# A change to a kernel

A Trainium2 kernel in raw Bass. Each change is traced through the code before it is run; then its result is given, and at the end why.

## The inputs

From the reference program:

~~~python
kernel_name = 'mk_adaln_d1_jaxref_r4_bd4b18'
~~~

The reference program's inputs, by name, type and shape:

~~~text
L0_attn_x: float32 [8, 1024, 256]
L0_attn_A: float32 [256, 256]
L0_attn_B: float32 [256, 256]
L0_attn_C: float32 [256, 256]
L0_attn_gamma: float32 [256]
L0_attn_beta: float32 [256]
L0_ffn_wf: float32 [256, 256]
L0_ffn_uf: float32 [256, 256]
L0_ffn_bf: float32 [256]
L0_ffn_wi: float32 [256, 256]
L0_ffn_ui: float32 [256, 256]
L0_ffn_bi: float32 [256]
L0_ffn_wc: float32 [256, 256]
L0_ffn_uc: float32 [256, 256]
L0_ffn_bc: float32 [256]
L0_ffn_wo: float32 [256, 256]
L0_ffn_uo: float32 [256, 256]
L0_ffn_bo: float32 [256]
L0_ffn_in_c: float32 [256]
L0_c: float32 [8, 256]
L0_wmod: float32 [256, 1536]
~~~

## The kernel

This version passes the check below. Parts that the changes do not touch are left out, as marked.

~~~python
import concourse.bass as bass
from concourse import mybir
from contextlib import ExitStack
class At:
    def __init__(self, i, c):
        self.i, self.c = i, c
    def lin(self, k, c0=0):
        c = k * self.c + c0
        return c if isinstance(self.i, int) else self.i * (2 * k) + c
    def half(self, k, back, c0=0):
        c = k * ((self.c - back) // 2) + c0
        return c if isinstance(self.i, int) else self.i * k + c
def adaln_kernel(nc, x, A, B, C, gamma, beta, wf, uf, bf, wi, ui, bi, wc, uc, bc, wo, uo, bo, in_c, cond, wmod, out):
# ... lines 14 to 19 left out
    P = 128
    NB, S, D = x.shape
    K = P // NB
    L = S // K
    H = D // P
    SKIP = 8
    PAIRS = L // 2
    SP0 = SKIP // 2
    RP1 = PAIRS - SP0
    W = 2 * D
    GROUP = 8
    NG = PAIRS // GROUP
    GC = 2 * GROUP * K
# ... lines 33 to 35 left out
    G0 = GROUP + 2
    O0 = 2 * GROUP + 2
    UNITS2 = O0 + PAIRS + 1
    TAIL = G0 + PAIRS
# ... lines 40 to 42 left out
    JOBS = {1: ["C", "wf"], 2: ["wi"], 3: ["wc", "uf"], 4: ["ui"], 5: ["uc", "wo"], 6: ["uo"]}
    x_v = x.rearrange("b (k t) d -> (b k) (t d)", k=K)
    out_v = out.rearrange("b (k t) d -> (b k) (t d)", k=K)
    wmod_v = wmod.rearrange("(k p) n -> p k n", p=P)
    h_park = nc.dram_tensor("h_park", [PAIRS, P, W], f32, kind="Internal").ap()
    ctx = ExitStack()
    with ctx:
        def sb(name, shape, dt=f32):
            return ctx.enter_context(nc.sbuf_tensor(name, shape, dt))
        def sem(name):
            return ctx.enter_context(nc.semaphore(name))
        ident = sb("ident", [P, P])
        ones = sb("ones", [P, 1])
# ... lines 56 to 69 stand in the diff
        sbt = sb("sbt", [P, D])
        gbT = sb("gbT", [P, H, NB])
        bias = sb("bias", [P, 4, H])
        c0 = sb("c0", [P, H])
        c0hi = sb("c0hi", [P, H], f32r)
        c0lo = sb("c0lo", [P, H], f32r)
        state = sb("state", [P, PAIRS * W])
        hi = sb("hi", [P, 2, H, NB, GC], f32r)
        lo = sb("lo", [P, 2, H, NB, GC], f32r)
# ... lines 79 to 89 stand in the diff
        gi = sb("gi", [P, H, GC])
        gg = sb("gg", [P, H, GC])
        cst = sb("cst", [P, H, GC])
# ... lines 93 to 98 stand in the diff
        ve = sb("ve", [P, 2])
        rstd = sb("rstd", [P, 2])
        rstdb = sb("rstdb", [P, 2])
        cnt = sb("cnt", [P, 1])
        miss = sb("miss", [1, 1])
        again = sb("again", [1, 1], i32)
        NAMES = ["B", "A", "C", "wf", "wi", "wc", "uf", "ui", "uc", "wo", "uo"]
        at = RAW * W
        raw = {n: state[:, at + i * W:at + (i + 1) * W].rearrange("p (m d) -> p m d", m=H) for i, n in enumerate(NAMES)}
        at += len(NAMES) * W
        wm = [state[:, at + 2 * j * W:at + 2 * (j + 1) * W].rearrange("p (k n) -> p k n", k=H) for j in range(3)]
        at += 6 * W
# ... lines 111 to 117 left out
        at += W
# ... lines 119 to 124 left out
        psR, psC, psT, psF, psI, psG, psW, psO = (bank(n) for n in (
            "psR", "psC", "psT", "psF", "psI", "psG", "psW", "psO"))
        psB = psW
        BANK = dict(zip(NAMES, (psI, psG, psI, psG, psI, psG, psO, psI, psG, psO, psI)))
        def place(name):
# ... lines 130 to 140 stand in the diff
            return two(u, psO, psI)
        def outb_of(u):
            return two(u, outb, h2tok)
        q_ident = sem("q_ident")
        q_table = sem("q_table")
        q_w = {n: sem("q_w_" + n) for n in NAMES}
        q_wm = [sem(f"q_wm{j}") for j in range(3)]
        q_cond = sem("q_cond")
        q_affine = sem("q_affine")
        q_bias = sem("q_bias")
        q_wT = sem("q_wT")
        q_whi = sem("q_whi")
        q_wlo = sem("q_wlo")
# ... lines 154 to 156 left out
        q_scT = sem("q_scT")
        q_mod = sem("q_mod")
        q_tab = sem("q_tab")
        q_tables = sem("q_tables")
        a_x = [sem(f"a_xin{i}") for i in range(2)]
        a_stats = sem("a_stats")
        a_mv = sem("a_mv")
        a_ve = sem("a_ve")
        a_rstd = sem("a_rstd")
        a_tmp = sem("a_tmp")
        a_h = sem("a_h")
# ... lines 168 to 173 stand in the diff
        a_pre = sem("a_pre")
        a_tanh = sem("a_tanh")
        a_end = sem("a_end")
        s_x = [sem(f"s_xin{i}") for i in range(2)]
        s_h = [sem(f"s_hin{i}") for i in range(2)]
# ... lines 179 to 184 stand in the diff
        s_stA = sem("s_stA")
        s_mvA = sem("s_mvA")
        s_veA = sem("s_veA")
        s_rA = sem("s_rA")
        s_tmpA = sem("s_tmpA")
        s_xg = sem("s_xg")
        s_x1 = sem("s_x1")
# ... lines 192 to 210 left out
        s_u = sem("s_u")
        s_W = sem("s_W")
        s_ws = sem("s_ws")
        s_ot = sem("s_ot")
        s_ob = sem("s_ob")
        s_TO = sem("s_TO")
        s_fin = sem("s_fin")
        s_out = [sem(f"s_out{i}") for i in range(2)]
        k_diff = sem("k_diff")
        k_sum = sem("k_sum")
# ... lines 221 to 228 stand in the diff
        r_over = sem("r_over")
        r_next = sem("r_next")
        def ranges(cuts, end):
            return list(zip(cuts, cuts[1:] + [end]))
        RUNS1 = ranges([*range(max(JOBS) + 3), RP1, RP1 + 1, RP1 + 2, RP1 + 3, RP1 + 4, RP1 + 5, RP1 + 6], UNITS1)
        cuts = {0, 1, 2, 3, 4, PAIRS, PAIRS + 1, O0 + 1, O0 + 2, UNITS2 - 1}
        for g in range(NG + 1):
            cuts |= {G0 + GROUP * g, G0 + GROUP * g + 1, G0 + GROUP * g - 1}
        RUNS2 = ranges(sorted(c for c in cuts if c < UNITS2 and c != G0 - 1), UNITS2)
# ... lines 238 to 250 left out
        def has(ref, first, n):
            return first <= ref < first + n
# ... lines 253 to 256 left out
        def row(v, k, off=0, n=W):
            return state[:, bass.ds(v * W + off, n)] if not isinstance(v, int) else state[:, v * W + off:v * W + off + n]
# ... lines 259 to 277 left out
        def _(sp):
            def loads():
                weights = dict(zip(("A", "B", "C", "wf", "wi", "wc", "uf", "ui", "uc", "wo", "uo"),
                                   (A, B, C, wf, wi, wc, uf, ui, uc, wo, uo)))
                for n, name in enumerate(NAMES):
# ... lines 283 to 286 left out
                    if name == "C":
                        for dst, src in ((gamma_b, gamma), (beta_b, beta)):
                            sp.dma_start(dst, src.rearrange("(o n) -> o n", o=1).broadcast_to([P, D])).then_inc(q_affine, 16)
                for j, src in enumerate((bf, bi, bc, bo)):
                    sp.dma_start(bias[:, j, :], src.rearrange("(m p) -> p m", p=P), allow_slow_non_contiguous=True).then_inc(q_bias, 16)
                sp.dma_start(c0[:, :], in_c.rearrange("(m p) -> p m", p=P), allow_slow_non_contiguous=True).then_inc(q_bias, 16)
            def unit1(v, ref):
                if has(ref, 0, PAIRS):
                    if ref >= 2:
                        sp.wait_ge(a_h, v.lin(2, -2))
                    p = pair1(v, ref, 0)
                    sp.dma_start(xin[:, ref % 2, :], x_v[:, bass.ds(p * W, W)]).then_inc(a_x[ref % 2], 16)
                if has(ref, 2, PAIRS):
                    sp.wait_ge(a_h, v.lin(2, -2))
                    p = pair1(v, ref, 2)
                    sp.dma_start(h_park[bass.ds(p, 1), :, :].rearrange("o p w -> p (o w)"),
                                 htok[:, ref % 2, :]).then_inc(a_park[ref % 2], 16)
                if ref == 1:
                    loads()
            def unit2(v, ref):
                if has(ref, 0, PAIRS):
                    if ref >= 2:
                        sp.wait_ge(s_x1, v.lin(2, -2))
                    sp.dma_start(xin[:, ref % 2, :], x_v[:, bass.ds(v.lin(W), W)]).then_inc(s_x[ref % 2], 16)
                    sp.dma_start(htok[:, ref % 2, :],
                                 h_park[bass.ds(v.lin(1), 1), :, :].rearrange("o p w -> p (o w)")).then_inc(s_h[ref % 2], 16)
                if has(ref, O0 + 1, PAIRS):
                    sp.wait_ge(s_fin, v.lin(1, -O0))
                    sp.dma_start(out_v[:, bass.ds(v.lin(W, -(O0 + 1) * W), W)], outb_of(ref - 1)[:, :]).then_inc(s_out[(ref - O0 - 1) % 2], 16)
            left = sp.alloc_register("rounds_sp")
            sp.reg_mov(left, K)
            with sp.Fori(0, left) as r:
                sp.dma_start(cn, cond).then_inc(q_cond, 16)
                sp.dma_start(wm[0], wmod_v[:, :, 0:W]).then_inc(q_wm[0], 16)
                walk(sp, RUNS1, unit1)
                sp.wait_ge(a_park[0], 16 * (PAIRS // 2))
                sp.wait_ge(a_park[1], 16 * (PAIRS // 2))
                sp.wait_ge(a_T, PAIRS)
                walk(sp, RUNS2, unit2)
                sp.wait_ge(s_out[0], 16 * (PAIRS // 2))
                sp.wait_ge(s_out[1], 16 * (PAIRS // 2))
                sp.wait_ge(k_flag, 1)
                sp.reg_mov(left, sp.value_load(again[0:1, 0:1], min_val=0, max_val=K))
                sp.wait_ge(r_over, r * 4 + 4)
                apart(sp)
                for s in per_round:
                    sp.sem_clear(s)
                sp.sem_inc(r_next, 1)
        @block.gpsimd
        def _(pool):
# ... lines 337 to 345 left out
            def unit1(v, ref):
                if has(ref, 1, PAIRS):
                    pool.wait_ge(a_mv, v.lin(2))
# ... lines 349 to 355 stand in the diff
                    pool.tensor_tensor(gi[:, :, :], gi[:, :, :], gg[:, :, :], ALU.mult).then_inc(s_ig, 1)
                if has(ref, 1, PAIRS):
                    pool.wait_ge(s_x[(ref - 1) % 2], v.half(16, 1, 16))
                    xg = xin[:, (ref - 1) % 2, :].rearrange("p (t d) -> p t d", t=2)
                    pool.tensor_tensor(xg, xg, gab[:, :].rearrange("p (o d) -> p o d", o=1).broadcast_to([P, 2, D]),
                                       ALU.add).then_inc(s_xg, 1)
                    pool.wait_ge(s_mvA, v.lin(2))
                    pool.tensor_tensor(ve[:, :], mv[:, :, 1], epst[:, :], ALU.add).then_inc(s_veA, 1)
                    pool.wait_ge(s_veA, v.lin(1))
                    pool.tensor_tensor(rstd[:, :], ve[:, :], mhalf[:, :], ALU.pow).then_inc(s_rA, 1)
                    pool.wait_ge(s_mvB, v.lin(2))
                    pool.wait_ge(s_rA, v.lin(1))
# ... lines 368 to 373 stand in the diff
                        o4 = ow_of(ref)[:, m * GC:(m + 1) * GC].rearrange("p (t b k) -> p t b k", t=2, b=NB)
                        g4 = gbT[:, m:m + 1, :].rearrange("p o (b k) -> p o b k", k=1).broadcast_to([P, 2, NB, K])
                        pool.tensor_tensor(o4, o4, g4, ALU.mult).then_inc(s_ob, 1)
            def body():
                walk(pool, RUNS1, unit1)
                pool.wait_ge(q_tables, 1)
# ... lines 380 to 382 left out
        def _(act):
            act.wait_ge(q_ident, 6)
            act.activation(cnt[:, :], ones[:, :], ACT.Sigmoid).then_inc(q_table, 1)
# ... lines 386 to 392 stand in the diff
                act.wait_ge(q_cond, 16)
                act.activation(csig, cn, ACT.Sigmoid).then_inc(q_sig, 1)
                weight("B")
                weight("A")
            def tanhs(sem_in, sem_out, v, tt, back, apart):
                if not apart:
                    act.wait_ge(sem_in, v.lin(4, -4 * back + 2 * tt + H))
                    act.activation(hs[:, tt, :, :], pre[:, :].rearrange("p (m n) -> p m n", m=H), ACT.Tanh).then_inc(sem_out, H)
                    return
                for m in range(H):
                    act.wait_ge(sem_in, v.lin(4, -4 * back + 2 * tt + m + 1))
                    act.activation(hs[:, tt, m, :], pre[:, m * P:(m + 1) * P], ACT.Tanh).then_inc(sem_out, 1)
            def unit1(v, ref):
                rec = has(ref, R1LAG, RP1)
                if rec:
                    tanhs(a_pre, a_tanh, v, 0, R1LAG, True)
                if has(ref, 2, PAIRS):
# ... lines 410 to 416 stand in the diff
                    act.wait_ge(a_B, v.lin(1, -2))
# ... lines 418 to 426 stand in the diff
                if has(ref, 2, PAIRS):
                    act.wait_ge(s_T, v.lin(1, -1))
                    for m in range(H):
                        act.activation(ring(hi, v, ref, 2, m), tposed(m), ACT.Copy).then_inc(s_hi, 1)
                if has(ref, O0, PAIRS) and pos(ref) == 0:
                    act.wait_ge(s_U, (ref - O0) // GROUP + 1)
                    if ref > O0:
                        act.wait_ge(s_ws, 2 * (ref - O0))
                    for m in range(H):
# ... lines 436 to 442 stand in the diff
                if has(ref, G0, PAIRS):
                    if ref > G0:
                        act.wait_ge(s_c, v.lin(1, -G0))
                    for n, (dst, src, fn, s) in enumerate(((gf, psF, ACT.Sigmoid, s_f), (gi, psI, ACT.Sigmoid, s_i),
                                                           (gg, psG, ACT.Tanh, s_g))):
                        act.wait_ge(s_gate, v.lin(3, -3 * G0 + n + 1))
                        for m in range(H):
                            act.activation(dst[:, m, :], src[:, m * GC:(m + 1) * GC], fn,
# ... lines 451 to 458 left out
        def _(dve):
            dve.wait_ge(q_ident, 6)
            n_tab = [0]
            def tab(ins):
                n_tab[0] += 1
                ins.then_inc(q_tab, 1)
            def tabs_done():
                dve.wait_ge(q_tab, n_tab[0])
            def prepare():
                dve.wait_ge(q_sig, 1)
                dve.tensor_tensor(csig, cn, csig, ALU.mult).then_inc(q_silu, 1)
                dve.wait_ge(q_scTp, 1)
                dve.tensor_copy(scT, psR[:, 0:H * NB].rearrange("p (k b) -> p k b", k=H)).then_inc(q_scT, 1)
# ... lines 472 to 480 stand in the diff
                tab(dve.tensor_scalar(cb1[:, :], psF[:, 0:D], 1.0, None, ALU.add))
                gbp = psR[:, D:D + H * NB].rearrange("p (k b) -> p k b", k=H)
                for src, up, down in ((psO[:, 0:D], ga, gmag), (gbp, gs, gm)):
                    tab(dve.tensor_scalar(up, src, 0.25, None, ALU.max))
                    tab(dve.tensor_scalar(down, src, -0.25, None, ALU.min))
                tabs_done()
                for src, up, down in ((psO[:, 0:D], ga, gmag), (gbp, gs, gm)):
                    tab(dve.scalar_tensor_tensor(up, src, 0.0, up, ALU.is_ge, ALU.mult))
                    tab(dve.scalar_tensor_tensor(down, src, 0.0, down, ALU.is_lt, ALU.mult))
                tabs_done()
                tab(dve.tensor_tensor(ga, ga, gmag, ALU.add))
                tab(dve.tensor_tensor(gbT[:, :, :], gs, gm, ALU.add))
# ... lines 493 to 497 left out
            def initial():
# ... lines 499 to 501 left out
                dve.tensor_tensor(c0lo[:, :], c0[:, :], c0hi[:, :].bitcast(f32), ALU.subtract).then_inc(q_tables, 1)
            def weight(name):
                if name in whi:
                    dve.wait_ge(q_whi, NAMES.index(name) + 1)
                    dve.tensor_tensor(wlo[name][:, :, :], BANK[name][:, :].rearrange("p (k d) -> p k d", k=H),
                                      whi[name][:, :, :].bitcast(f32), ALU.subtract).then_inc(q_wlo, 1)
            def adds(sem_in, sem_out, v, tt, back, p, apart):
                if not apart:
                    dve.wait_ge(sem_in, v.lin(4, -4 * back + 2 * tt + H))
                    xb = row(p, 1).rearrange("p (m t n) -> p m t n", m=H, t=2)[:, :, tt, :]
                    dve.tensor_tensor(pre[:, :].rearrange("p (m n) -> p m n", m=H),
                                      psR[:, 0:D].rearrange("p (m n) -> p m n", m=H), xb, ALU.add).then_inc(sem_out, H)
                    return
                for m in range(H):
                    dve.wait_ge(sem_in, v.lin(4, -4 * back + 2 * tt + m + 1))
                    xb = row(p, 1, m * 2 * P + tt * P, P)
                    dve.tensor_tensor(pre[:, m * P:(m + 1) * P], (psR, psF)[m][:, 0:P], xb, ALU.add).then_inc(sem_out, 1)
            def halfw(t, tt):
                return t[:, tt * D:(tt + 1) * D]
            def stats(src, s_in, s_out, v, back, dst):
                for tt in range(2):
                    dve.bn_stats(st[:, tt, :], halfw(src, tt)).then_inc(s_in, 1)
                dve.wait_ge(s_in, v.lin(2, -2 * back + 2))
                apart(dve)
                for tt in range(2):
                    dve.bn_aggr(dst[:, tt, :], st[:, tt, :]).then_inc(s_out, 1)
            def unit1(v, ref):
                rec, norm = has(ref, R1LAG, RP1), has(ref, 1, PAIRS)
                src, dst = xin[:, (ref - 1) % 2, :], htok[:, (ref - 1) % 2, :]
                if rec:
                    dve.wait_ge(a_xb, v.lin(1, 1 - R1LAG))
# ... lines 533 to 538 stand in the diff
                    if ref >= 3:
                        dve.wait_ge(a_T, v.lin(1, -2))
# ... lines 541 to 556 stand in the diff
                        dve.wait_ge(a_mv, v.lin(2))
                    apart(dve)
                    for tt in range(2):
                        dve.bn_stats(st[:, tt, :], halfw(xin[:, ref % 2, :], tt)).then_inc(a_stats, 1)
                if ref == 2:
                    tables()
                for name in JOBS.get(ref - 1, []):
                    weight(name)
                if ref == max(JOBS):
                    initial()
            def unit2(v, ref):
                rec, post, outp = has(ref, 0, PAIRS), has(ref, 1, PAIRS), has(ref, O0, PAIRS)
                bk = (ref - 1) % 2
                if rec:
                    adds(s_r, s_pre, v, 0, 0, v.lin(1), ref < G0)
                if has(ref, G0 + 1, PAIRS):
                    dve.wait_ge(s_fc, v.lin(1, -G0))
                    dve.wait_ge(s_ig, v.lin(1, -G0))
                    dve.tensor_tensor(cst[:, :, :], gf[:, :, :], gi[:, :, :], ALU.add).then_inc(s_c, 1)
                if post:
                    dve.wait_ge(s_C, v.lin(1))
                    dve.wait_ge(s_h[bk], v.half(16, 1, 16))
                    if ref >= 2:
                        dve.wait_ge(s_h2, v.lin(2, -2))
                    dve.tensor_tensor(y, psC[:, :], htok[:, bk, :], ALU.add).then_inc(s_y, 1)
# ... lines 582 to 593 left out
                if post:
# ... lines 595 to 600 left out
                    for tt in range(2):
                        dve.wait_ge(s_tmpA, v.lin(2, -1 + tt))
                        dve.scalar_tensor_tensor(row(v.lin(1, -1), 1, tt * D, D), halfw(y, tt), rstd[:, tt:tt + 1],
                                                 halfw(xin[:, bk, :], tt), ALU.mult, ALU.add).then_inc(s_x1, 1)
                if rec:
                    adds(s_r, s_pre, v, 1, 0, v.lin(1), ref < G0)
                    if ref == SP0 - 1:
                        dve.wait_ge(s_tanh, 4 * SP0)
                        dve.tensor_copy(h_skip[:, :].rearrange("p (m n) -> p m n", m=H), hs[:, 1, :, :]).then_inc(s_skip, 1)
# ... lines 610 to 613 left out
                if outp:
                    dve.wait_ge(s_W, v.lin(1, -O0 + 1))
                    if pos(ref) == 0:
                        dve.wait_ge(s_u, 2 * ((ref - O0) // GROUP + 1))
                    if ref > O0:
                        dve.wait_ge(s_TO, v.lin(1, -O0 if ref < TAIL else -O0 - 1))
                    p = v.lin(1, -O0 - GROUP * ((ref - O0) // GROUP))
                    for m in range(H):
                        dve.tensor_tensor(
                            ow_of(ref)[:, m * GC:(m + 1) * GC].rearrange("p (t b k) -> p b t k", t=2, b=NB),
                            psW_of(ref)[:, m * GC:(m + 1) * GC].rearrange("p (b t k) -> p b t k", b=NB, t=2),
                            uvec[:, m:m + 1, bass.ds(p * (2 * K), 2 * K)].rearrange("p o (t k) -> p o t k", t=2)
                            .broadcast_to([P, NB, 2, K]),
                            ALU.add).then_inc(s_ws, 1)
                if has(ref, O0 + 1, PAIRS):
                    dve.wait_ge(s_TO, v.lin(1, -O0))
                    back = O0 + 2 if ref - 1 < TAIL else O0 + 3
                    if ref >= back:
                        dve.wait_ge(s_out[(ref - back) % 2], v.half(16, back, 16))
                    dve.tensor_tensor(outb_of(ref - 1)[:, :], psO_of(ref - 1)[:, :], row(v.lin(1, -O0 - 1), 1), ALU.add).then_inc(s_fin, 1)
                if post:
                    dve.wait_ge(s_mvB, v.lin(2))
                    for tt in range(2):
                        dve.scalar_tensor_tensor(halfw(y, tt), row(v.lin(1, -1), 1, tt * D, D), mvb[:, tt, 0:1], cb1[:, :],
                                                 ALU.subtract, ALU.mult).then_inc(s_tmpB, 1)
                    dve.wait_ge(s_rB, v.lin(1))
                    if ref >= 2:
                        dve.wait_ge(s_T, v.lin(1, -1))
                    for tt in range(2):
                        dve.wait_ge(s_tmpB, v.lin(2, -1 + tt))
                        dve.scalar_tensor_tensor(h2tok[:, tt * D:(tt + 1) * D], halfw(y, tt), rstdb[:, tt:tt + 1], sbt[:, :],
                                                 ALU.mult, ALU.add).then_inc(s_h2, 1)
                if has(ref, G0, PAIRS):
                    dve.wait_ge(s_f, v.lin(2, -2 * G0 + 2))
                    if pos(ref) == 0:
                        prev = c0[:, :].rearrange("p (m o) -> p m o", o=1).broadcast_to([P, H, GC])
                    else:
                        prev = cst[:, :, :]
                    dve.tensor_tensor(gf[:, :, :], gf[:, :, :], prev, ALU.mult).then_inc(s_fc, 1)
                if ref == PAIRS + 1:
# ... lines 654 to 660 stand in the diff
                    dve.wait_ge(k_diff, 3)
                    dve.reduce_sum(cnt[:, :], pre[:, :], AX.X).then_inc(k_diff, 1)
                if ref == PAIRS + 3 + GROUP - 2:
                    dve.wait_ge(k_sum, 1)
                    dve.tensor_scalar(miss[:, :], psR[0:1, 0:1], P * D - 0.5, float(K), ALU.is_lt, ALU.mult).then_inc(k_diff, 1)
                    dve.wait_ge(k_diff, 5)
                    dve.tensor_copy(again[:, :], miss[:, :]).then_inc(k_flag, 1)
            def body():
                n_tab[0] = 0
                prepare()
                dve.tensor_copy(hs[:, 1, :, :], h_skip[:, :].rearrange("p (m n) -> p m n", m=H)).then_inc(a_end, 1)
                walk(dve, RUNS1, unit1)
                dve.wait_ge(a_tanh, 4 * RP1)
                dve.tensor_copy(h_end[:, :].rearrange("p (m n) -> p m n", m=H), hs[:, 1, :, :]).then_inc(a_end, 1)
                dve.wait_ge(a_end, 2)
                to = hs[:, 1, :, :].rearrange("p m (b k) -> p (m b) k", b=NB)
                dve.tensor_copy(to[:, :, 1:K], h_end[:, :].rearrange("p (m k) -> p m k", k=K)[:, :, 0:K - 1]).then_inc(a_end, 1)
                dve.memset(to[:, :, 0:1], 0.0).then_inc(a_end, 1)
                dve.wait_ge(a_xb, PAIRS)
# ... lines 680 to 682 left out
        def _(pe):
            pe.wait_ge(q_ident, 6)
            def table(j, ps):
                pe.wait_ge(q_wm[j], 16)
                for k in range(H):
                    last = pe.matmul(ps[:, :], scE[:, k, :, :].rearrange("p b n -> p (b n)"), wm[j][:, k, :],
                                     start=(k == 0), stop=(k == H - 1))
                last.then_inc(q_mod, 1)
            def weight(name):
                pe.wait_ge(q_w[name], 16)
                n, last, split = place(name)
                if last is None and BANK[name] is psO:
                    pe.wait_ge(q_tab, 14)
                if last is not None:
                    pe.wait_ge(q_whi, last + 1)
                    if split:
                        pe.wait_ge(q_wlo, split)
                for k in range(H):
                    for m in range(H):
                        ins = pe.transpose(BANK[name][:, k * D + m * P:k * D + (m + 1) * P],
                                           raw[name][:, m, k * P:(k + 1) * P], ident[:, :])
                ins.then_inc(q_wT, 1)
            def prepare():
                pe.wait_ge(q_silu, 1)
                for k in range(H):
                    last = pe.transpose(psR[:, k * NB:(k + 1) * NB], csig[:, k * P:(k + 1) * P], ident[0:NB, 0:NB])
# ... lines 709 to 713 left out
            def tables():
                table(1, psO)
                table(2, psF)
                for m in range(H):
                    for k in range(H):
                        last = pe.matmul(psR[:, D + m * NB:D + (m + 1) * NB], wm[2][:, k, D + m * P:D + (m + 1) * P],
                                         scT[:, k, :], start=(k == 0), stop=(k == H - 1))
                last.then_inc(q_mod, 1)
            def recur(sem_in, sem_free, sem_out, v, tt, back, first, apart):
                for k in range(H):
                    if not first:
                        pe.wait_ge(sem_in, v.lin(4, -4 * back + 2 * tt - 1 + k))
                    for m in range(H):
                        if k == 0 and m == 1 and apart and not first:
                            pe.wait_ge(sem_free, v.lin(4, -4 * back + 2 * tt))
# ... lines 729 to 736 left out
            def unit1(v, ref):
                rec = has(ref, R1LAG, RP1)
                if rec:
                    if ref == R1LAG:
                        pe.wait_ge(a_end, 1)
                        pe.wait_ge(q_whi, 2)
                    recur(a_tanh, a_pre, a_r, v, 0, R1LAG, ref == R1LAG, True)
                if has(ref, 2, PAIRS):
# ... lines 745 to 750 stand in the diff
                                                htok[:, ref % 2, tt * D + m * P:tt * D + (m + 1) * P], ident[:, :])
                    last.then_inc(a_T, 1)
# ... lines 753 to 766 stand in the diff
                if rec:
                    recur(a_tanh, a_pre, a_r, v, 1, R1LAG, False, True)
                times_b(1)
                if ref == 0:
                    tables()
                for name in JOBS.get(ref, []):
                    weight(name)
            def split3(ps, name, xhi, xlo, start, stop):
                n = 0
                for m in range(H):
                    for k in range(H):
                        for w, xx in ((whi, xhi), (whi, xlo), (wlo, xhi)):
                            n += 1
                            last = pe.matmul(ps[:, m * GC:(m + 1) * GC], w[name][:, k, m * P:(m + 1) * P], xx(k),
                                             start=(start and n == 1), stop=(stop and n == 6 * H), skip_group_check=True)
                return last
# ... lines 783 to 792 stand in the diff
                        return
                    if n == 0 and pos(ref) == 0:
                        pe.wait_ge(s_hi, 2 * GROUP * (g + 1))
                        pe.wait_ge(s_lo, 2 * GROUP * (g + 1))
                    if ref > G0:
                        pe.wait_ge((s_f, s_i, s_g)[n], v.lin(2, -2 * G0))
                    split3((psF, psI, psG)[n], ("wf", "wi", "wc")[n],
                           lambda k: hi[:, g % 2, k, bass.ds(b, 1), :].rearrange("p o n -> p (o n)"),
                           lambda k: lo[:, g % 2, k, bass.ds(b, 1), :].rearrange("p o n -> p (o n)"), True, False)
                def gate_c(n):
                    if not gates:
                        return
                    if pos(ref) == 0:
                        xhi, xlo = (lambda k: c0hi[:, k:k + 1].broadcast_to([P, GC])), (lambda k: c0lo[:, k:k + 1].broadcast_to([P, GC]))
                    else:
                        xhi, xlo = (lambda k: chi[:, k, :]), (lambda k: clo[:, k, :])
                        if n == 0:
                            pe.wait_ge(s_chi, v.lin(1, -G0 - g))
                            pe.wait_ge(s_clo, v.lin(1, -G0 - g))
                    split3((psF, psI, psG)[n], ("uf", "ui", "uc")[n], xhi, xlo, False, True).then_inc(s_gate, 1)
                if rec:
                    if ref == 0:
# ... lines 815 to 823 stand in the diff
                    elif ref > O0:
                        pe.wait_ge(s_ws, v.lin(2, -2 * O0 if ref < TAIL else -2 * O0 - 2))
                    og = (ref - O0) // GROUP
                    p = v.lin(1, -O0 - GROUP * og)
                    split3(psW_of(ref), "wo", lambda k: hi[:, og % 2, k, :, bass.ds(p * (2 * K), 2 * K)],
                           lambda k: lo[:, og % 2, k, :, bass.ds(p * (2 * K), 2 * K)], True, True).then_inc(s_W, 1)
                if has(ref, 2, PAIRS):
# ... lines 831 to 834 left out
                    for tt in range(2):
                        for m in range(H):
                            last = pe.transpose(psT[:, m * 2 * P + tt * P:m * 2 * P + (tt + 1) * P],
                                                h2tok[:, tt * D + m * P:tt * D + (m + 1) * P], ident[:, :])
                    last.then_inc(s_T, 1)
                if has(ref, O0 + 1, PAIRS):
                    pe.wait_ge(s_ob, v.lin(2, -2 * O0))
                    if ref == TAIL + 1:
                        pe.wait_ge(s_i, 2 * PAIRS)
                    elif ref > O0 + 1:
                        pe.wait_ge(s_fin, v.lin(1, -O0 - 1 if ref - 1 < TAIL else -O0 - 2))
                    for tt in range(2):
                        for m in range(H):
                            last = pe.transpose(psO_of(ref - 1)[:, tt * D + m * P:tt * D + (m + 1) * P],
                                                ow_of(ref - 1)[:, m * GC + tt * P:m * GC + (tt + 1) * P], ident[:, :])
                    last.then_inc(s_TO, 1)
                if has(ref, O0, PAIRS) and pos(ref) == 0:
                    pe.wait_ge(s_c, ref - G0)
                    pe.wait_ge(s_y, min(ref, PAIRS))
                    for m in range(H):
                        for k in range(H):
                            last = pe.matmul(psC[:, m * GC:(m + 1) * GC], uoT[:, k, m * P:(m + 1) * P], cst[:, k, :],
                                             start=(k == 0), stop=(k == H - 1))
                    last.then_inc(s_U, 1)
                gate_x(0)
                if rec:
                    recur(s_tanh, s_pre, s_r, v, 1, 0, False, ref < G0)
                if ref == PAIRS + 2:
                    pe.wait_ge(k_diff, 4)
                    pe.matmul(psR[0:1, 0:1], cnt[:, :], ones[:, :], start=True, stop=True).then_inc(k_sum, 1)
                gate_x(1)
                gate_x(2)
                if rec:
                    if ref >= 1:
# ... lines 869 to 875 stand in the diff
            def body():
# ... lines 877 to 883 stand in the diff
_INS = ["L0_attn_x", "L0_attn_A", "L0_attn_B", "L0_attn_C", "L0_attn_gamma", "L0_attn_beta",
        "L0_ffn_wf", "L0_ffn_uf", "L0_ffn_bf", "L0_ffn_wi", "L0_ffn_ui", "L0_ffn_bi", "L0_ffn_wc", "L0_ffn_uc",
        "L0_ffn_bc", "L0_ffn_wo", "L0_ffn_uo", "L0_ffn_bo", "L0_ffn_in_c", "L0_c", "L0_wmod"]
# ... lines 887 to 902 left out
~~~

## The check

Each version is built for the chip and then run in the instruction-level simulator with its race detector on. The run must end, and the outputs must be finite and agree with the reference within bounds. A version can fail by a data race, a semaphore race, a deadlock, NaN or inf, wrong values, a read of memory that it has not written, or a refusal by the build. The simulator fills memory that was never written with NaN and refuses most reads of bytes that still belong to an earlier tile. The race detector takes semaphore waits and drains, with what follows from them, as order. Queue order serves between TensorE's matmuls and transposes, except in the row-tile case below; on another engine it does not order a compute instruction's write after an earlier compute instruction's read, whatever the distance. It also counts as data races, when nothing orders them, two engines on one PSUM bank and 32-partition quadrant, reads included; two matmuls from different row tiles of one tiling mode into one bank and quadrant; and two Pool instructions in which different Q7 cores both read or both write the same 16 partitions, the cores being counted from each operand's start partition. A wait on an engine's compute instruction covers its earlier compute instructions. Most reads of SBUF or PSUM bytes last written under another tensor's name are refused, padding included.

## Change 1, to the kernel above

~~~diff
--- before.py
+++ after.py
@@ -56,14 +56,10 @@
         mhalf = sb("mhalf", [P, 2])
         epst = sb("epst", [P, 2])
         AT = sb("AT", [P, H, D])
-        BT = sb("BT", [P, H, D])
-        CT = sb("CT", [P, H, D])
         uoT = sb("uoT", [P, H, D])
-        SPLIT = ["wf", "wi", "wc", "uf", "ui", "uc", "wo"]
+        SPLIT = ["C", "wf", "wi", "wc", "uf", "ui", "uc", "wo"]
         whi = {n: sb(n + "T_hi", [P, H, D], f32r) for n in SPLIT}
         wlo = {n: sb(n + "T_lo", [P, H, D], f32r) for n in SPLIT}
-        ca1 = sb("ca1", [P, D])
-        sa = sb("sa", [P, D])
         gag = sb("gag", [P, D])
         gab = sb("gab", [P, D])
         cb1 = sb("cb1", [P, D])
@@ -79,11 +75,12 @@
         xin = sb("xin", [P, 2, W])
         htok = sb("htok", [P, 2, W])
         h2tok = sb("h2tok", [P, W])
-        hT = sb("hT", [P, 2, W])
-        y = hT[:, 0, :]
+        y = sb("y", [P, W])[:, :]
         outb = sb("outb", [P, W])
         pre = sb("pre", [P, D])
         hs = sb("hs", [P, 2, H, P])
+        hs_hi = sb("hs_hi", [P, 2, H, P], f32r)
+        hs_lo = sb("hs_lo", [P, 2, H, P], f32r)
         h_skip = sb("h_skip", [P, D])
         h_end = sb("h_end", [P, D])
         gf = sb("gf", [P, H, GC])
@@ -93,6 +90,9 @@
         chi = sb("chi", [P, H, GC], f32r)
         clo = sb("clo", [P, H, GC], f32r)
         uvec = sb("uvec", [P, H, GC])
+        whi["B"], wlo["B"] = chi, clo
+        ca1, sa = uvec[:, 0, :], uvec[:, 1, :]
+        hmT_hi, hmT_lo = (r[:, 0, 0, 0:4, :].rearrange("p (i c) n -> p i (c n)", i=2) for r in (hi, lo))
         st = sb("st", [P, 2, 6])
         mv = sb("mv", [P, 2, 2])
         mvb = sb("mvb", [P, 2, 2])
@@ -130,11 +130,11 @@
             n = NAMES.index(name)
             before = [x for x in range(n) if BANK[NAMES[x]] is BANK[name]]
             last = before[-1] if before else None
-            return n, last, sum(x in SPLIT for x in NAMES[:last + 1]) if before else 0
+            return n, last, sum(x in whi for x in NAMES[:last + 1]) if before else 0
         def two(u, one, other):
             return other if u >= TAIL and u % 2 == TAIL % 2 else one
         def ow_of(u):
-            return two(u, hT[:, 1, :], y)
+            return two(u, xin[:, 0, :], y)
         def psW_of(u):
             return two(u, psW, psF)
         def psO_of(u):
@@ -168,6 +168,8 @@
         a_park = [sem(f"a_park{i}") for i in range(2)]
         a_T = sem("a_T")
         a_hT = sem("a_hT")
+        a_hl = sem("a_hl")
+        a_sc = sem("a_sc")
         a_B = sem("a_B")
         a_xb = sem("a_xb")
         a_r = sem("a_r")
@@ -179,6 +181,8 @@
         s_r = sem("s_r")
         s_pre = sem("s_pre")
         s_tanh = sem("s_tanh")
+        s_hsh = sem("s_hsh")
+        s_hsl = sem("s_hsl")
         s_skip = sem("s_skip")
         s_C = sem("s_C")
         s_y = sem("s_y")
@@ -221,8 +225,8 @@
         k_flag = sem("k_flag")
         s_apart = sem("s_apart")
         per_round = [*q_w.values(), *q_wm, q_cond, q_affine, q_bias, q_wT, q_whi, q_wlo, q_sig, q_silu, q_scTp,
-                     q_scT, q_mod, q_tab, q_tables, *a_x, a_stats, a_mv, a_ve, a_rstd, a_tmp, a_h, *a_park, a_T, a_hT, a_B, a_xb, a_r, a_pre,
-                     a_tanh, a_end, *s_x, *s_h, s_r, s_pre, s_tanh, s_skip, s_C, s_y, s_stA, s_mvA, s_veA, s_rA,
+                     q_scT, q_mod, q_tab, q_tables, *a_x, a_stats, a_mv, a_ve, a_rstd, a_tmp, a_h, *a_park, a_T, a_hT, a_hl, a_sc, a_B, a_xb, a_r, a_pre,
+                     a_tanh, a_end, *s_x, *s_h, s_r, s_pre, s_tanh, s_hsh, s_hsl, s_skip, s_C, s_y, s_stA, s_mvA, s_veA, s_rA,
                      s_tmpA, s_xg, s_x1, s_stB, s_mvB, s_veB, s_rB, s_tmpB, s_h2, s_T, s_hi, s_lo, s_gate, s_f,
                      s_i, s_g, s_fc, s_ig, s_c, s_chi, s_clo, s_U, s_u, s_W, s_ws, s_ot, s_ob, s_TO, s_fin,
                      *s_out, k_diff, k_sum, k_flag, s_apart]
@@ -349,7 +353,19 @@
                     pool.tensor_tensor(ve[:, :], mv[:, :, 1], epst[:, :], ALU.add).then_inc(a_ve, 1)
                     pool.wait_ge(a_ve, v.lin(1))
                     pool.tensor_tensor(rstd[:, :], ve[:, :], mhalf[:, :], ALU.pow).then_inc(a_rstd, 1)
+                    if ref == 1:
+                        pool.wait_ge(q_tab, 2)
+                    pool.wait_ge(a_sc, v.lin(2))
+                    h = htok[:, (ref - 1) % 2, :].rearrange("p (t d) -> p t d", t=2)
+                    pool.tensor_tensor(h, h, sa.rearrange("p (o d) -> p o d", o=1).broadcast_to([P, 2, D]),
+                                       ALU.add).then_inc(a_h, 2)
+            def state_low(v, tt):
+                pool.wait_ge(s_hsh, v.lin(2, tt + 1))
+                pool.tensor_tensor(hs_lo[:, tt, :, :], hs[:, tt, :, :], hs_hi[:, tt, :, :].bitcast(f32),
+                                   ALU.subtract).then_inc(s_hsl, 1)
             def unit2(v, ref):
+                if has(ref, 0, PAIRS):
+                    state_low(v, 0)
                 if has(ref, G0 + 1, PAIRS):
                     pool.wait_ge(s_i, v.lin(2, -2 * G0))
                     pool.wait_ge(s_g, v.lin(2, -2 * G0))
@@ -368,6 +384,8 @@
                     pool.tensor_tensor(ve[:, :], mvb[:, :, 1], epst[:, :], ALU.add).then_inc(s_veB, 1)
                     pool.wait_ge(s_veB, v.lin(1))
                     pool.tensor_tensor(rstdb[:, :], ve[:, :], mhalf[:, :], ALU.pow).then_inc(s_rB, 1)
+                if has(ref, 0, PAIRS):
+                    state_low(v, 1)
                 if has(ref, O0, PAIRS):
                     pool.wait_ge(s_ot, v.lin(1, -O0 + 1))
                     for m in range(H):
@@ -386,7 +404,7 @@
             act.wait_ge(q_table, 1)
             def weight(name):
                 act.wait_ge(q_wT, NAMES.index(name) + 1)
-                dst = {"A": AT, "B": BT, "C": CT, "uo": uoT}.get(name)
+                dst = {"A": AT, "uo": uoT}.get(name)
                 dst = whi[name] if dst is None else dst
                 act.activation(dst[:, :, :], BANK[name][:, :].rearrange("p (k d) -> p k d", k=H), ACT.Copy).then_inc(q_whi, 1)
             def prepare():
@@ -410,7 +428,13 @@
                     act.wait_ge(a_T, v.lin(1, -1))
                     if ref >= 4:
                         act.wait_ge(a_B, v.lin(1, -3))
-                    act.activation(hT[:, ref % 2, :], psT[:, :], ACT.Copy).then_inc(a_hT, 1)
+                    act.activation(hmT_hi[:, ref % 2, :], psT[:, :], ACT.Copy).then_inc(a_hT, 1)
+                if has(ref, 1, PAIRS):
+                    act.wait_ge(a_rstd, v.lin(1))
+                    for tt in range(2):
+                        act.wait_ge(a_tmp, v.lin(2, tt - 1))
+                        h = htok[:, (ref - 1) % 2, tt * D:(tt + 1) * D]
+                        act.activation(h, h, ACT.Copy, scale=rstd[:, tt:tt + 1]).then_inc(a_sc, 1)
                 if rec:
                     tanhs(a_pre, a_tanh, v, 1, R1LAG, True)
                 if has(ref, 3, PAIRS):
@@ -418,9 +442,17 @@
                     act.activation(row(pair1(v, ref, 3), 1), psB[:, :], ACT.Copy).then_inc(a_xb, 1)
                 for name in JOBS.get(ref, []):
                     weight(name)
+            def state_of(v, ref, tt):
+                if ref > 0:
+                    act.wait_ge(s_hsl, v.lin(2, tt - 1))
+                tanhs(s_pre, s_tanh, v, tt, 0, ref < G0)
+                act.wait_ge(s_tanh, v.lin(4, 2 * tt + 2))
+                if ref > 0:
+                    act.wait_ge(s_C, v.lin(1))
+                act.activation(hs_hi[:, tt, :, :], hs[:, tt, :, :], ACT.Copy).then_inc(s_hsh, 1)
             def unit2(v, ref):
                 if has(ref, 0, PAIRS):
-                    tanhs(s_pre, s_tanh, v, 0, 0, ref < G0)
+                    state_of(v, ref, 0)
                 if has(ref, G0 + 1, PAIRS) and pos(ref - 1) < GROUP - 1:
                     act.wait_ge(s_c, v.lin(1, -G0))
                     act.activation(chi[:, :, :], cst[:, :, :], ACT.Copy).then_inc(s_chi, 1)
@@ -436,7 +468,7 @@
                         act.activation(uvec[:, m, :], psC[:, m * GC:(m + 1) * GC], ACT.Identity,
                                        bias=bias[:, 3, m:m + 1]).then_inc(s_u, 1)
                 if has(ref, 0, PAIRS):
-                    tanhs(s_pre, s_tanh, v, 1, 0, ref < G0)
+                    state_of(v, ref, 1)
                 if has(ref, O0, PAIRS):
                     act.wait_ge(s_ws, v.lin(2, -2 * O0 + 2))
                     act.activation(ow_of(ref), ow_of(ref), ACT.Tanh).then_inc(s_ot, 1)
@@ -472,9 +504,10 @@
                 dve.tensor_copy(scE, psR[:, 0:H * NB].rearrange("p (k b o) -> p k b o", k=H, o=1)
                                 .broadcast_to([P, H, NB, K])).then_inc(q_scT, 1)
                 dve.wait_ge(q_mod, 1)
-                tab(dve.tensor_scalar(ca1[:, :], psC[:, D:W], 1.0, None, ALU.add))
-                tab(dve.tensor_copy(sa[:, :], psC[:, 0:D]))
+                tab(dve.tensor_scalar(ca1, psC[:, D:W], 1.0, None, ALU.add))
+                tab(dve.tensor_copy(sa, psC[:, 0:D]))
                 tabs_done()
+                weight("B")
             def tables():
                 dve.wait_ge(q_mod, 4)
                 tab(dve.tensor_copy(sbt[:, :], psO[:, D:W]))
@@ -533,6 +566,8 @@
                     adds(a_r, a_pre, v, 0, R1LAG, v.lin(1), True)
                 if norm:
                     dve.wait_ge(a_stats, v.lin(2))
+                    if ref >= 2:
+                        dve.wait_ge(a_ve, v.lin(1, -1))
                     apart(dve)
                     for tt in range(2):
                         dve.bn_aggr(mv[:, tt, :], st[:, tt, :]).then_inc(a_mv, 1)
@@ -541,16 +576,14 @@
                         dve.wait_ge(a_park[(ref - 1) % 2], v.half(16, 1))
                     for tt in range(2):
                         dve.wait_ge(a_mv, v.lin(2, tt - 1))
-                        dve.scalar_tensor_tensor(halfw(dst, tt), halfw(src, tt), mv[:, tt, 0:1], ca1[:, :],
+                        dve.scalar_tensor_tensor(halfw(dst, tt), halfw(src, tt), mv[:, tt, 0:1], ca1,
                                                  ALU.subtract, ALU.mult).then_inc(a_tmp, 1)
                 if rec:
                     adds(a_r, a_pre, v, 1, R1LAG, v.lin(1), True)
-                if norm:
-                    dve.wait_ge(a_rstd, v.lin(1))
-                    for tt in range(2):
-                        dve.wait_ge(a_tmp, v.lin(2, tt - 1))
-                        dve.scalar_tensor_tensor(halfw(dst, tt), halfw(dst, tt), rstd[:, tt:tt + 1], sa[:, :],
-                                                 ALU.mult, ALU.add).then_inc(a_h, 1)
+                if has(ref, 2, PAIRS):
+                    dve.wait_ge(a_hT, v.lin(1, -1))
+                    dve.tensor_tensor(hmT_lo[:, ref % 2, :], psT[:, :], hmT_hi[:, ref % 2, :].bitcast(f32),
+                                      ALU.subtract).then_inc(a_hl, 1)
                 if has(ref, 0, PAIRS):
                     dve.wait_ge(a_x[ref % 2], v.half(16, 0, 16))
                     if norm:
@@ -654,7 +687,7 @@
                     dve.tensor_tensor(pre[:, :].rearrange("p (m n) -> p m n", m=H), hs[:, 1, :, :],
                                       h_end[:, :].rearrange("p (m n) -> p m n", m=H), ALU.subtract).then_inc(k_diff, 1)
                     dve.wait_ge(k_diff, 1)
-                    near = hT[:, 0, 0:D]
+                    near = y[:, 0:D]
                     dve.tensor_scalar(near, pre[:, :], -TOL, None, ALU.is_ge).then_inc(k_diff, 1)
                     dve.wait_ge(k_diff, 2)
                     dve.scalar_tensor_tensor(pre[:, :], pre[:, :], TOL, near, ALU.is_le, ALU.mult).then_inc(k_diff, 1)
@@ -745,6 +778,7 @@
                     pe.wait_ge(a_h, v.lin(2, -2))
                     if ref >= 3:
                         pe.wait_ge(a_hT, v.lin(1, -2))
+                        pe.wait_ge(a_hl, v.lin(1, -2))
                     for tt in range(2):
                         for m in range(H):
                             last = pe.transpose(psT[:, m * 2 * P + tt * P:m * 2 * P + (tt + 1) * P],
@@ -753,14 +787,20 @@
                 def times_b(m):
                     if not has(ref, 3, PAIRS):
                         return
+                    if ref == 3 and m == 0:
+                        pe.wait_ge(q_whi, 1)
+                        pe.wait_ge(q_wlo, 1)
                     if m == 0:
                         pe.wait_ge(a_hT, v.lin(1, -2))
+                        pe.wait_ge(a_hl, v.lin(1, -2))
                         if ref >= 4:
                             pe.wait_ge(a_xb, v.lin(1, -3))
-                    h = hT[:, (ref - 3) % 2, :].rearrange("p (k n) -> p k n", k=H)
+                    n = 0
                     for k in range(H):
-                        last = pe.matmul(psB[:, m * 2 * P:(m + 1) * 2 * P], BT[:, k, m * P:(m + 1) * P], h[:, k, :],
-                                         start=(k == 0), stop=(k == H - 1))
+                        for w, h in ((whi, hmT_hi), (whi, hmT_lo), (wlo, hmT_hi)):
+                            n += 1
+                            last = pe.matmul(psB[:, m * 2 * P:(m + 1) * 2 * P], w["B"][:, k, m * P:(m + 1) * P],
+                                             h[:, (ref - 3) % 2, k * 2 * P:(k + 1) * 2 * P], start=(n == 1), stop=(n == 3 * H))
                     if m == H - 1:
                         last.then_inc(a_B, 1)
                 times_b(0)
@@ -783,10 +823,15 @@
             def unit2(v, ref):
                 rec, gates = has(ref, 0, PAIRS), has(ref, G0, PAIRS)
                 g, b = grp(ref), v.lin(1, -G0 - GROUP * grp(ref))
-                def project(tt):
+                def project(tt, back):
+                    pe.wait_ge(s_hsh, v.lin(2, -2 * back + tt + 1))
+                    pe.wait_ge(s_hsl, v.lin(2, -2 * back + tt + 1))
+                    n = 0
                     for k in range(H):
-                        last = pe.matmul(psC[:, tt * D:(tt + 1) * D], hs[:, tt, k, :], CT[:, k, :],
-                                         start=(k == 0), stop=(k == H - 1))
+                        for h, c in ((hs_hi, whi), (hs_hi, wlo), (hs_lo, whi)):
+                            n += 1
+                            last = pe.matmul(psC[:, tt * D:(tt + 1) * D], h[:, tt, k, :], c["C"][:, k, :],
+                                             start=(n == 1), stop=(n == 3 * H))
                     return last
                 def gate_x(n):
                     if not gates:
@@ -815,9 +860,7 @@
                         pe.wait_ge(a_end, 4)
                     recur(s_tanh, s_pre, s_r, v, 0, 0, ref == 0, ref < G0)
                 if has(ref, 1, PAIRS):
-                    if not rec:
-                        pe.wait_ge(s_tanh, 4 * PAIRS)
-                    project(1).then_inc(s_C, 1)
+                    project(1, 1).then_inc(s_C, 1)
                 if has(ref, O0, PAIRS):
                     if ref == TAIL:
                         pe.wait_ge(s_f, 2 * PAIRS)
@@ -869,7 +912,7 @@
                         pe.wait_ge(s_y, v.lin(1))
                     if has(ref, O0, PAIRS) and pos(ref) == 0:
                         pe.wait_ge(s_u, 2 * ((ref - O0) // GROUP + 1))
-                    project(0)
+                    project(0, 0)
                 gate_c(0)
                 gate_c(1)
                 gate_c(2)
@@ -877,7 +920,7 @@
                 prepare()
                 walk(pe, RUNS1, unit1)
                 pe.wait_ge(q_whi, len(NAMES))
-                pe.wait_ge(q_wlo, len(SPLIT))
+                pe.wait_ge(q_wlo, len(whi))
                 pe.wait_ge(q_tables, 1)
                 walk(pe, RUNS2, unit2)
             rounds(pe, body, "pe")
~~~

### Trace

1. The hunks, in order:
   - Allocations: `BT`, `CT`, `ca1`, `sa` and `hT` go. `C` joins `SPLIT`; `y`, `hs_hi` and `hs_lo` are new.
   - Aliases: `whi["B"], wlo["B"] = chi, clo`; `ca1`, `sa` on `uvec`; `hmT_hi`, `hmT_lo` on `hi`, `lo`.
   - `place` counts over `whi`.
   - `ow_of` takes `xin[:, 0, :]` where it took `hT[:, 1, :]`.
   - Semaphores `a_hl`, `a_sc`, `s_hsh`, `s_hsl`, all added to `per_round`.
   - Pool: the shift by `sa`, and `state_low`.
   - ACT: `hmT_hi`, scaling by `rstd`, `state_of`.
   - DVE: `weight("B")`, an `a_ve` wait, `hmT_lo`; the old normalising block goes.
   - PE: three-term `times_b` and `project`, and final waits on `len(whi)`.

2. Shapes and space. `hs` as [P, 2, H, P] viewed against D, and `psC[:, m * GC:(m + 1) * GC]` for two m in a 512-column bank, fit H=2, D=256, W=512, GC=256. Then `chi` [P,2,256] can hold a transposed B. `hi[:, 0, 0, 0:4, :]` is 4 x 256, giving [P,2,512]. Removed bytes per partition: 2048+2048+1024+1024+4096 = 10240. Added: 4096 for C, 2048 for `y`, 4096 for `hs_hi` and `hs_lo` = 10240. No growth.

3. Does `place` still count correctly? `C` uses psI with last=0, so `split` is 1, and DVE's first `q_wlo` is B's from `prepare`. For `wi`, last=2 and split=2 (B, C). For `wf`, last=1 and split=1. DVE's order B, C, wf, … matches, and `len(whi)` is 9. Closed.

4. Phase 1 normalisation, unit ref. DVE raises `a_tmp` to 2·ref; ACT waits 2·ref-1 and 2·ref, then raises `a_sc` to 2·ref; Pool waits `a_sc` at 2·ref and adds 2 to `a_h`. At ref=1 that gives 2, 2, 2. `sa` is covered for Pool by `q_tab` 2. The removed block held DVE's `a_rstd` and `a_tmp` waits. Is `mv` still safe? `bn_aggr` at ref waits `a_stats` 2·ref, whose bn_stats were issued after the prior unit's `a_tmp` instructions, and `a_ve` ref-1 covers Pool's read. `ve` and `rstd` are rewritten only after Pool has passed `a_sc`, which ACT raises after `a_rstd`. Both close.

5. `hmT`. ACT at ref raises `a_hT` to ref-1; DVE waits for that, then reads psT and raises `a_hl` to ref-1. PE's next psT transposes wait both at ref-2 in their own unit, so DVE and PE do not share psT unordered. Slot reuse: at ref=5 ACT waits `a_B` 2, which is PE unit 4 reading slot 1, the slot being overwritten. DVE inherits it through `a_hT`. Each `start=(n == 1)` group finishes before the other half starts in psB. `chi`, `hi` and `uvec` are reused in phase 2 only behind later PE instructions. These close.

6. Phase 2 state. Pool raises `s_hsl` to 2·ref+tt+1; ACT at ref waits 2·ref+tt-1, the previous use of that half. `s_C` equals ref once PE unit ref has run `project(1, 1)`, which waits both new semaphores at 2·ref, supplied by unit ref-1. At ref=1: 2 and 2; ACT then waits `s_C` 1. PE issues that project before anything needing ACT's unit-1 half 0, so there is no cycle. Pool's `state_low(v, 1)` follows waits on `s_mvA` and `s_mvB` fed by DVE from `s_C` of the same unit; no loop there either. Tail: at ref=PAIRS, `project(1, 1)` waits 2·PAIRS, the full count.

7. `ow_of`. Question: when is `xin[:, 0, :]` its buffer? `two(u, one, other)` returns `other if u >= TAIL and u % 2 == TAIL % 2 else one`. So `one`, now `xin[:, 0, :]`, is used for every u below TAIL, starting at u=O0=2·8+2=18, and not merely in the tail. The former buffer `hT[:, 1, :]` had no loads in phase 2.

8. Are x loads finished by unit 18? `state` has PAIRS·W columns, and the `raw`, `wm` and following slices consume at least RAW·W + 11·W + 6·W + W of it, so PAIRS is at least 18; `GROUP * NG` covering PAIRS makes it at least 24. TAIL is 10+PAIRS, at least 34. SP loads `xin[:, ref % 2, :]` for every ref below PAIRS. At ref=18 it waits `s_x1` 34 (DVE unit 17) and issues a DMA into `xin[:, 0, :]` that raises `s_x[0]`.

9. DVE unit 18 runs `if outp:` waiting `s_W` 1, `s_u` 2, with no `s_TO` wait at ref 18, then writes `ow_of(18)`, which is `xin[:, 0, :]`. Does anything printed make that write follow the DMA, or the DMA follow it? The wait for pair 18's arrival is Pool's `pool.wait_ge(s_x[(ref - 1) % 2], v.half(16, 1, 16))` at ref=19. Pool's unit-18 wait is on slot 1. The SP wait of 34 is satisfied by DVE unit 17, before the DVE write, and SP waits for nothing from the output path. The Trainium skill's DMA page makes the full completion semaphore the ordering a kernel has, and DVE holds none for this DMA.

10. So at unit 18 a DMA write and DVE writes hit the same bytes in either order. ACT's `ACT.Tanh` in place and Pool's multiply by `gbT` touch them too. Later, ref=19's `xg` add reads xin slot 0 holding output-gate data or x, whichever landed last. The same holds at ref 20, 22, … up to PAIRS. Values would be wrong as well, but the unordered pair comes first.

11. Weighing: the new phase 1 and state handshakes close, space is level, and no wait cycle appears. The `ow_of` buffer overlaps live x loads from unit 18 on every schedule, with no semaphore between DMA and DVE. The forecast is a data race on `xin`, ahead of any comparison of values.

Verdict before the run: it fails with a data race (chance of passing: 4 in 100).

### Result

The version failed with a data race.

~~~text
RaceCondition: Single-core race (core 0)
WRITE(xin) without proper synchronization with prior op WRITE(xin) that updates s_xin0 to 160, but this WRITE only waited on s_xin0 >= 144. The prior op is SDMA packets on HWDGE queue of SP (qSPDynamicHW) engines 0,1,2,3,4,5,6,7,8,9,10,11,12,13,14,15 (#122 on engine 0).
Prior Instruction I-279 :  SP DMACopy wait:S[s_x1]>=34 out=[dt.float32@xin_set:[[1024, 128], [1, 512]]] in=[dt.float32@in_L0_attn_x_dram_set+9216:[[16384, 128], [1, 512]]] queue=qSPDynamicHW mode=Copy oob_is_err=True cce_op=AluOpType.bypass single_packet=False ant_dge_precooked=True  update:S[s_xin0]+=16
Current Instruction I-3936 : DVE TensorTensor wait:S[s_u]>=2 out=[dt.float32@xin_set:[[1024, 128], [16, 8], [128, 2], [1, 16]]] in=[dt.float32@psW_set:[[512, 128], [1, 256]], dt.float32@uvec_set:[[512, 128], [0, 8], [1, 32]]] op=AluOpType.add  update:S[s_ws]++1
~~~

## Trying a fix

Step 9 found this fault. The prior op is SP's unit-18 load, `s_x1` 34, raising `s_xin0` to 160; the current op is DVE's `ow_of(18)` write, covered only to 144. The repair must supply an idle buffer: finishing in place in `state` frees `outb`.

~~~diff
--- before.py
+++ after.py
@@ -135,5 +135,5 @@
             return other if u >= TAIL and u % 2 == TAIL % 2 else one
         def ow_of(u):
-            return two(u, xin[:, 0, :], y)
+            return two(u, outb[:, :], y)
         def psW_of(u):
             return two(u, psW, psF)
@@ -317,5 +317,5 @@
                 if has(ref, O0 + 1, PAIRS):
                     sp.wait_ge(s_fin, v.lin(1, -O0))
-                    sp.dma_start(out_v[:, bass.ds(v.lin(W, -(O0 + 1) * W), W)], outb_of(ref - 1)[:, :]).then_inc(s_out[(ref - O0 - 1) % 2], 16)
+                    sp.dma_start(out_v[:, bass.ds(v.lin(W, -(O0 + 1) * W), W)], row(v.lin(1, -O0 - 1), 1)).then_inc(s_out[(ref - O0 - 1) % 2], 16)
             left = sp.alloc_register("rounds_sp")
             sp.reg_mov(left, K)
@@ -664,5 +664,5 @@
                     if ref >= back:
                         dve.wait_ge(s_out[(ref - back) % 2], v.half(16, back, 16))
-                    dve.tensor_tensor(outb_of(ref - 1)[:, :], psO_of(ref - 1)[:, :], row(v.lin(1, -O0 - 1), 1), ALU.add).then_inc(s_fin, 1)
+                    dve.tensor_tensor(row(v.lin(1, -O0 - 1), 1), psO_of(ref - 1)[:, :], row(v.lin(1, -O0 - 1), 1), ALU.add).then_inc(s_fin, 1)
                 if post:
                     dve.wait_ge(s_mvB, v.lin(2))
~~~

`outb` now holds only the output gate, under the `s_TO` waits that guarded `hT[:, 1, :]`. Each final sum replaces its own `state` row, whose earlier readers are done, and SP sends that row after `s_fin`. SP already waits for all of `s_out` before the round ends. Space is unchanged. The main risk is the store's register-held SBUF offset; a later fault in the tail, hidden so far, is the other. Passing looks likely. Chance of passing: 76 in 100.

The patched version passed the check.

The run confirms the repair in the simulator, including the store from a `state` row at a register-held offset; the patched version was not run on a chip. The patch cures the fault: the gate buffer leaves the bytes that x loads fill. It gives up no part of the change and adds no wait. It leaves `outb_of` without a printed use, and DVE's `s_out` waits before the final sums, which no longer guard a reused buffer, look removable by the printed lines.

## Why change 1 failed

The Trainium skill's DMA page supplies the deciding rule: a wait on a DMA's full completion count orders a later access after its write, and DVE holds none for this load. Before the change, `hT[:, 1, :]` protected these lines, as no phase 2 load writes it. A chip would meet the fault too: the DMA may land before or after the add, so x or the gate value is lost, and even a fixed order would leave both users on live bytes.

The trace in hindsight. Steps 7 to 9 decided it, and their deciding points hold: the selector serves slot 0 from unit 18, the load waits 34, and DVE holds no wait for that load.

Step 9's "SP waits for nothing from the output path" holds for the unit-18 load; from unit 19 SP does wait `s_fin`.

Step 8's bound of 24 for `PAIRS` holds, and the message gives the exact number: the row step 16384 = 64·256 gives `L` = 64 and `PAIRS` = 32, so `TAIL` = 42 and the last slot-0 load is unit 30.

Step 10's "The same holds at ref 20, 22, … up to PAIRS" is false of the `xg` adds it follows: they read slot 0 at odd units, 19, 21, … 31, and the even units are those of the slot-0 loads, the last being 30. Step 10's wrong values were not run to a comparison; the patched version lacks that overlap. Its pass also supports, in the simulator only, the closings in steps 3 to 6.

To carry over. When a change moves a working buffer onto an existing tile, list every unit in which the selector returns it and compare that range with the units in which DMAs still load the tile. Where they overlap, look for a wait on each load's full count before the write that follows it. That wait alone is not enough: the write must also come after the last read of the loaded data, and the next load after the last use of the working buffer.
